# A change to a kernel

A Trainium2 kernel in raw Bass. Each change is traced through the code before it is run; then its result is given, and at the end why.

## The inputs

The reference program's inputs, by name, type and shape:

~~~text
x: float32 [1, 2048, 256]
ctx_1024: float32 [1, 1601, 256]
mask_BxSxS2_ik1: int32 [1, 2048, 1601]
L0_attn_wq: float32 [256, 256]
L0_attn_w_down: float32 [256, 128]
L0_attn_wk_up: float32 [128, 256]
L0_attn_wv_up: float32 [128, 256]
L0_attn_wo: float32 [256, 256]
L0_xattn_Wq: float32 [1024, 256]
L0_xattn_bq: float32 [1024]
L0_xattn_Wk: float32 [1024, 256]
L0_xattn_bk: float32 [1024]
L0_xattn_Wv: float32 [1024, 256]
L0_xattn_bv: float32 [1024]
L0_xattn_Wo: float32 [256, 1024]
L0_xattn_bo: float32 [256]
L0_ffn_weight: float32 [256, 256]
L0_ffn_ln_gamma: float32 [256]
L0_ffn_ln_beta: float32 [256]
~~~

## The kernel

This version passes the check below. Parts that the changes do not touch are left out, as marked.

~~~python
from contextlib import ExitStack
import concourse.bass as bass
from concourse import mybir
F32 = mybir.dt.float32
BF16 = mybir.dt.bfloat16
F32R = mybir.dt.float32r
I32 = mybir.dt.int32
U32 = mybir.dt.uint32
ALU = mybir.AluOpType
ACT = mybir.ActivationFunctionType
AX_X = mybir.AxisListType.X
ReduceOp = bass.bass_isa.ReduceOp
P = 128
T, E = 2048, 256
EC = E // P
H, D = 16, 16
HALF = D // 2
TILES = T // P
BLK = 512
NB = T // BLK
TPB = BLK // P
PAGE = 64
G = 4
NG = H // G
# ... lines 25 to 33 stand in the diff
STACK = SHIFTED + TPB
S2 = 1601
S2_TILES = -(-S2 // P)
S2_TAIL = S2 - (S2_TILES - 1) * P
DH = 1024
HC = DH // P
X_SCALE = float(DH) ** -0.5
X_FILL = -(2.0 ** 15) / X_SCALE
QB, FFN_EPS, FFN_LN_EPS = 128.0, 1e-5, 1e-3
# ... lines 43 to 68 stand in the diff
    return views
# ... lines 70 to 81 stand in the diff
        return ctx.enter_context(nc.sbuf_tensor(name, shape, dt))
# ... lines 83 to 105 stand in the diff
    w_lat = room[:, 512:512 + EC * P].rearrange("p (c e) -> p c e", c=EC)
    w_k, w_v, lat_t = room[:, 768:1024], room[:, 1024:1280], room[:, 1280:1280 + BLK]
    xn = attn
    stats = sb("stats", [P, TILES, 6])
# ... lines 110 to 114 left out
    warm = sb("warm", [P, P + BLK], F32R)
# ... lines 116 to 135 left out
    lat_ready = sem("lat_ready")
    lat_copied = sem("lat_copied")
    v_ready = sem("v_ready")
    v_copied = sem("v_copied")
# ... lines 140 to 155 stand in the diff
    s_ready = sem("s_ready")
    exp_done = sem("exp_done")
    pv_done = sem("pv_done")
    o_copied = sem("o_copied")
# ... lines 160 to 162 left out
    units = [max_units(b) for b in range(NB)]
    steps = [TPB * (b + 1) for b in range(NB)]
    order = [(b, g) for b in range(NB) for g in range(NG)]
    stream = []
    for k, (b, _) in enumerate(order):
# ... lines 168 to 171 left out
    def cut(k):
        if k + 2 >= len(order):
            return len(stream)
        b, g = order[k + 2]
        return stream.index(("unit", k + 2, 0)) + AHEAD[b][min(g, 1)] + 1
# ... lines 177 to 192 left out
        for at, (what, kk, n) in enumerate(parts[k + 1]):
# ... lines 194 to 196 left out
    def index(b, g):
        return g + NG * b
    def first_col(b, s):
        return max(0, s - TPB * b) * P
    def following(b, g):
        if g + 1 < NG:
            return b, g + 1
        return (b + 1, 0) if b + 1 < NB else None
    def groups(b, body):
        for g in range(NG):
            body(b, g)
    with nc.Block() as block:
        @block.sync
        def _(sp):
            x_tiles = io["x"].rearrange("(t p) e -> p t e", p=P)
            for tb in range(NB):
                tiles = slice(tb * TPB, (tb + 1) * TPB)
# ... lines 214 to 256 stand in the diff
                    src = io[source].rearrange("(c p) e -> p c e", p=P)[:, first:last, :]
                    sp.dma_start(into[name][:, :, 0:E], src).then_inc(prefetched, 16)
                sp.dma_start(into["ctx_t"], io["ctxT"].rearrange("(c p) s -> p c s", p=P)).then_inc(prefetched, 16)
                with nc.allow_non_contiguous_dma(reason="bias vectors by partition"):
                    for name, source in (("cw_q", "bq"), ("b_k", "bk"), ("b_v", "bv")):
                        src = io[source].rearrange("(c p o) -> p c o", p=P, o=1)
# ... lines 263 to 271 stand in the diff
            nc.gpsimd.memset(minus_half[:, :], -0.5).then_inc(const_ready, 1)
            nc.gpsimd.memset(eps[:, :], LN_EPS).then_inc(const_ready, 1)
            nc.gpsimd.memset(v_all[:, :, :, D:VW], 1.0).then_inc(const_ready, 1)
            pool.wait_ge(const_ready, 3)
            def norm(tb):
                tiles = slice(tb * TPB, (tb + 1) * TPB)
# ... lines 278 to 280 left out
                nc.gpsimd.tensor_tensor(rstd[:, tiles], var[:, tiles], minus_half[:, :], ALU.pow)\
                    .then_inc(rstd_done, 1)
            def rotate(tb):
                for u in range(4):
# ... lines 285 to 309 stand in the diff
                for k in range(TPB):
                    nc.vector.bn_stats(out=stats[:, tb * TPB + k, :], in_=x[:, tb * TPB + k, :])\
                        .then_inc(stats_done, 1)
# ... lines 313 to 315 left out
            def norm(tb):
                dve.wait_ge(rstd_done, tb + 1)
                for k in range(TPB):
                    t = tb * TPB + k
                    nc.vector.tensor_scalar(xn[:, t, :], x[:, t, :], mv[:, t, 0:1], rstd[:, t:t + 1],
                                            ALU.subtract, ALU.mult).then_inc(xn_ready, 1)
            def turn_by_angle(tb, s):
                dve.wait_ge(qk_ready, tb * 2 + s + 1)
                even, odd = qk_bank[s]
                for u, a, b in ((2 * s, cos, sin), (2 * s + 1, sin, cos)):
                    if tb:
                        dve.wait_ge(rot_done, (tb - 1) * 4 + u + 1)
                    nc.vector.tensor_tensor(prod_a[:, u, :], even, a[:, tb, :], ALU.mult).then_inc(prod_done, 1)
# ... lines 329 to 346 stand in the diff
            dve.wait_ge(x_loaded[1], 16)
            measure(1)
            norm(0)
            for tb in range(NB):
                if tb + 2 < NB:
                    dve.wait_ge(x_loaded[tb + 2], 16)
                    measure(tb + 2)
                if tb == 0:
# ... lines 355 to 367 stand in the diff
                    dve.wait_ge(m_ready, at + 1)
                    if what == "unit":
# ... lines 370 to 377 stand in the diff
                        if n == len(units[b]) - 1:
# ... lines 379 to 392 stand in the diff
                            dve.wait_ge(out_done, index(b, g))
                        view = bank.rearrange("p (r h w) -> p r h w", r=TPB, h=G)
                        nc.vector.reciprocal(rsum[:, :, :], view[:, :, :, D]).then_inc(rsum_done, 1)
                        dve.wait_ge(rsum_done, index(b, g) + 1)
                        dst = attn[:, TPB * b:TPB * (b + 1), g * G * D:(g + 1) * G * D]
                        nc.vector.tensor_tensor(dst.rearrange("p r (h d) -> p r h d", h=G), view[:, :, :, 0:D],
                                                rsum[:, :, :].unsqueeze(3).to_broadcast([P, TPB, G, D]),
                                                ALU.mult).then_inc(out_done, 1)
                        dve.wait_ge(out_done, index(b, g) + 1)
# ... lines 402 to 407 left out
        def _(act):
            nc.scalar.dma_start(w_q, io["wq"].rearrange("(c p) e -> p c e", p=P)).then_inc(w_loaded, 16)
            nc.scalar.dma_start(w_lat, io["w_down"].rearrange("(c p) e -> p c e", p=P)).then_inc(w_loaded, 16)
            nc.scalar.dma_start(w_k, io["wk_up"]).then_inc(w_loaded, 16)
            nc.scalar.dma_start(w_v, io["wv_up"]).then_inc(w_loaded, 16)
            for tb in range(NB):
                for name, tile in (("cos", cos), ("sin", sin)):
                    src = bass.AP(io[name].tensor, tb * BLK, [[T, HALF], [0, H], [1, BLK]])
                    nc.scalar.dma_start(tile[:, tb, :], src).then_inc(rope_loaded[tb], 16)
            def take(tb):
                for c in range(EC):
# ... lines 419 to 422 left out
                    nc.scalar.activation(xn_t[:, tb % 2, c, :], x_bank[c], ACT.Copy).then_inc(xt_copied, 1)
            def latent(tb):
                act.wait_ge(lat_ready, tb + 1)
                if tb:
                    act.wait_ge(qk_ready, tb * 2)
                    act.wait_ge(v_ready, tb * 2)
                nc.scalar.activation(lat_t, lat_bank, ACT.Copy).then_inc(lat_copied, 1)
            def values(tb, k):
                act.wait_ge(v_ready, tb * 2 + k + 1)
# ... lines 432 to 443 stand in the diff
                if tb + 1 < NB:
# ... lines 445 to 463 stand in the diff
                if n >= 2:
                    act.wait_ge(pv_done, n - 1)
                for h in range(G):
                    act.wait_ge(s_ready, n * G + h + 1)
# ... lines 468 to 487 stand in the diff
        @block.tensor
        def _(pe):
            def turn(tb):
# ... lines 491 to 498 left out
            def queries(tb):
                pe.wait_ge(xt_copied, tb * EC + EC)
                if tb:
                    pe.wait_ge(prod_done, tb * 8 - 4)
# ... lines 503 to 514 left out
            def keys(tb):
                pe.wait_ge(lat_copied, tb + 1)
                if tb:
                    pe.wait_ge(prod_done, tb * 8)
# ... lines 519 to 522 left out
            def values(tb):
                if tb:
                    pe.wait_ge(v_copied, tb * 2)
                for k in range(TPB):
                    last = nc.tensor.matmul(v_bank[k // 2][:, (k % 2) * E:(k % 2 + 1) * E],
                                            lat_t[:, k * P:(k + 1) * P], w_v, start=True, stop=True)
                    if k % 2:
                        last.then_inc(v_ready, 1)
            def maxima(entries):
                for what, b, g, n, at, since_last, bank in entries:
# ... lines 533 to 547 stand in the diff
                            last = nc.tensor.transpose(bank[:, r * P:(r + 1) * P], out_t[:, g, r * P:(r + 1) * P],
                                                       ident[:, :])
                        last.then_inc(m_ready, 1)
                        pe.wait_ge(m_ready, at + 1)
                        pe.sem_inc(o_turned, 1)
            def scores(b, g, s, h):
                n = s_base(b, g) + s
# ... lines 555 to 564 stand in the diff
                pe.wait_ge(exp_done, n * G + G)
                if s == 0:
                    pe.wait_ge(o_copied, index(b, g))
                for h in range(G):
                    last = nc.tensor.matmul(o_bank[32 * h:32 * h + VW, col:BLK], v_all[:, s, g * G + h, :],
                                            probs[:, s % 2, h, col:BLK], start=s == 0, stop=s == steps[b] - 1)
                last.then_inc(pv_done, 1)
            def group(b, g):
                entries = list(entries_of(b, g))
                pairs = [((b, g), s) for s in range(1, steps[b])]
                if following(b, g):
                    pairs.append((following(b, g), 0))
                weights = [BLK - first_col(where[0], s) for where, s in pairs]
                done = 0
                for i, (where, s) in enumerate(pairs):
                    if s == 0:
# ... lines 581 to 587 stand in the diff
                        maxima(entries[done:int(due)])
                        done = max(done, int(due))
                    weigh(b, g, s - 1 if s else steps[b] - 1)
# ... lines 591 to 593 left out
                if not following(b, g):
                    weigh(b, g, steps[b] - 1)
            pe.wait_ge(warm_ready, 1)
            for n in range(24):
                half = slice(n % 2 * 64, n % 2 * 64 + 54)
# ... lines 599 to 606 left out
            for tb in range(NB):
                if tb + 1 < NB:
                    turn(tb + 1)
                keys(tb)
                values(tb)
                if tb + 1 < NB:
                    latents(tb + 1)
                    queries(tb + 1)
# ... lines 615 to 625 stand in the diff
                if b + 1 < NB:
                    stack_in(b + 1)
                groups(b, group)
            maxima(entries_of(NB, 0))
def fold(nc, ctx, io, keep, psum):
    def sb(name, shape, dt=F32):
        return ctx.enter_context(nc.sbuf_tensor(name, shape, dt))
    def sem(name):
        return ctx.enter_context(nc.semaphore(name))
# ... lines 635 to 641 stand in the diff
    b_o = sb("b_o", [P, E])
    w_vo, ones = keep["w_vo"], keep["ones"]
    row_w = sb("row_w", [P, E + 1])
# ... lines 645 to 649 left out
    attn_t = sb("attn_t", [P, EC, BLK])
# ... lines 651 to 695 left out
    with nc.Block() as block:
        @block.sync
        def _(sp):
            sp.dma_start(b_o[:, :], bass.AP(io["bo"].tensor, 0, [[0, P], [1, E]])).then_inc(b_o_loaded, 16)
            sp.dma_start(ffn_w[:, :, :], io["ffn_w"].rearrange("(c p) e -> p c e", p=P)).then_inc(ffn_w_loaded, 16)
# ... lines 701 to 704 left out
            for h in range(2):
                sp.dma_start(keep["mask"][:, h, :], masks[h]).then_inc(keep["mask_loaded"][h], 16)
        @block.gpsimd
        def _(pool):
            nc.gpsimd.memset(eps[:, :], LN_EPS).then_inc(set_done, 1)
            nc.gpsimd.memset(minus_half[:, :], -0.5).then_inc(set_done, 1)
            nc.gpsimd.memset(ones[:, :], 1.0).then_inc(ones_set, 1)
# ... lines 712 to 725 left out
        def _(dve):
# ... lines 727 to 732 left out
            def norm(tb):
# ... lines 734 to 744 left out
                for k in range(TPB):
                    nc.vector.tensor_scalar(xn[:, k, :], x[:, tb * TPB + k, :], mv[:, k, 0:1], rstd[:, k:k + 1],
                                            ALU.subtract, ALU.mult).then_inc(xn_ready, 1)
# ... lines 748 to 779 left out
            nc.vector.tensor_tensor(w_tern[:, :, :], above[:, :, :], ffn_w[:, :, :], ALU.subtract).then_inc(tern_step, 1)
        @block.scalar
        def _(act):
            def take(n):
                act.wait_ge(w_ready, n + 1)
                bank = w_bank[n % 2]
                dst = {2: w_qk[:, 0, :], 3: w_qk[:, 1, :], 4: w_vo[:, 0, :], 5: w_vo[:, 1, :], 6: bias_c[:, :]}[n]
                last = nc.scalar.activation(dst, bank[:, 0:EC if n == 6 else E], ACT.Copy)
                last.then_inc(w_copied, 1)
            def turn_attn(tb):
                act.wait_ge(y_ready, tb * 2)
                for c in range(EC):
                    act.wait_ge(a_ready, tb * EC + c + 1)
                    nc.scalar.activation(attn_t[:, c, :], a_bank[c], ACT.Copy).then_inc(a_copied, 1)
            def turn_norm(tb):
                for c in range(EC):
                    act.wait_ge(n_ready, in_n.index(("norm", tb)) * EC + c + 1)
                    nc.scalar.activation(x2_t[:, c, tb, :], n_bank[c], ACT.Copy).then_inc(n_copied, 1)
            def query(tb):
                act.wait_ge(n_ready, in_n.index(("query", tb)) * EC + EC)
# ... lines 800 to 803 left out
            steps = {"turn": turn_attn, "norm": turn_norm, "query": query,
# ... lines 805 to 809 left out
        def _(pe):
# ... lines 811 to 814 left out
            def job(n):
# ... lines 816 to 819 left out
                bank, c = w_bank[n % 2], n % 2
# ... lines 821 to 854 left out
            def normed(tb):
                pe.wait_ge(xn_ready, tb * TPB + TPB)
                pe.wait_ge(n_copied, in_n.index(("norm", tb)) * EC)
# ... lines 858 to 862 left out
            def query(tb):
                pe.wait_ge(n_copied, in_n.index(("query", tb)) * EC)
# ... lines 865 to 870 left out
            def total(_):
# ... lines 872 to 874 left out
                nc.tensor.matmul(sum_at, ones[:, :], abs_sum[:, :], start=True, stop=True).then_inc(abs_everywhere, 1)
            steps = {"turn": turn, "output": output, "norm": normed, "query": query, "job": job, "sum": total}
            for what, n in ORDER:
                steps[what](n)
def cross(nc, ctx, io, keep, psum):
    def sb(name, shape, dt=F32):
        return ctx.enter_context(nc.sbuf_tensor(name, shape, dt))
    def sem(name):
        return ctx.enter_context(nc.semaphore(name))
    x, ident = keep["x"], keep["ident"]
    ctx_t, v_out = keep["ctx_t"], keep["v_out"]
# ... lines 886 to 888 left out
    zeros = sb("zeros_s2", [P, S2])
# ... lines 890 to 909 left out
    NCH = len(CHUNKS)
# ... lines 911 to 918 left out
    v_ready = sem("v_ready3")
# ... lines 920 to 954 left out
    with nc.Block() as block:
        @block.sync
        def _(sp):
            masks = io["mask"].rearrange("(t p) s -> t p s", p=P)
            with sp.Fori(0, PAIRS - 1) as k:
                for h in range(2):
                    sp.wait_ge(e_taken, 2 * k + h + 1)
                    sp.dma_start(mask[:, h, :], masks[2 * k + (h + 2)]).then_inc(mask_loaded[h], 16)
        @block.gpsimd
        def _(pool):
            nc.gpsimd.memset(zeros[:, :], 0.0).then_inc(set_done, 1)
# ... lines 966 to 984 left out
            def finish(i):
# ... lines 986 to 988 left out
                if isinstance(i, int):
                    row = x3[:, i, :]
                else:
                    row = x3[:, bass.ds(i, 1), :].rearrange("p o e -> p (o e)")
                nc.gpsimd.tensor_tensor(row, zg[:, :], beta[:, :], ALU.add).then_inc(xn3_done, 1)
# ... lines 994 to 1011 left out
        def _(dve):
# ... lines 1013 to 1023 left out
            def scale_row(i):
# ... lines 1025 to 1027 left out
                nc.vector.tensor_scalar(z[:, :], x[:, i, :], mv[:, 0:1], scale[:, :],
                                        ALU.subtract, ALU.mult).then_inc(z_done, 1)
# ... lines 1030 to 1033 left out
            def body(i, h, last):
                for n, (j, m) in enumerate(CHUNKS):
                    if n % 2:
                        rows = P if n < NCH - 1 else S2_TAIL
                        dve.wait_ge(y_ready, i)
                        dve.wait_ge(t_ready, i * NCH + n + 1)
                        nc.vector.tensor_copy(p_t[0:rows, j:j + m, :].rearrange("p j q -> p (j q)"),
                                              t_bank[n % 3][0:rows, 0:m * P]).then_inc(t_copied_v, 1)
# ... lines 1042 to 1066 left out
        def _(act):
            def prepare(i, h):
                act.wait_ge(e_ready, i - 1)
                src = queries[:, :, :, :].rearrange("p c b t -> p c (b t)")[:, :, bass.ds(i * P, P)]
                nc.scalar.activation(qc_t[:, h, :, :], src, ACT.Copy).then_inc(qc_copied, 1)
# ... lines 1072 to 1075 left out
            def body(i, h, last):
                if not isinstance(i, int) or i + 2 < TILES:
                    prepare(i + 2, h)
                for n, (j, m) in enumerate(CHUNKS):
                    if n % 2 == 0:
                        act.wait_ge(y_ready, i)
                        act.wait_ge(t_ready, i * NCH + n + 1)
                        nc.scalar.activation(p_t[:, j:j + m, :].rearrange("p j q -> p (j q)"),
                                             t_bank[n % 3][:, 0:m * P], ACT.Copy).then_inc(t_copied_a, 1)
# ... lines 1085 to 1087 left out
            for h in range(2):
                src = queries[:, :, 0, h * P:(h + 1) * P]
                nc.scalar.activation(qc_t[:, h, :, :], src, ACT.Copy).then_inc(qc_copied, 1)
            for n, tiles in enumerate(V_JOBS):
                act.wait_ge(v_ready, n + 1)
                for m, j in enumerate(tiles):
                    rows = keys_of(j)
# ... lines 1095 to 1099 left out
            for tb in range(NB):
                for c in range(EC):
                    act.wait_ge(x3_turned, tb * EC + c + 1)
                    nc.scalar.activation(x3_t[:, c, tb, :], x_bank[tb][c], ACT.Copy).then_inc(x3_copied, 1)
        @block.tensor
        def _(pe):
# ... lines 1106 to 1114 left out
            def body(i, h, last):
# ... lines 1116 to 1118 left out
                for n, (j0, m) in enumerate(CHUNKS):
                    if n == 3:
                        pe.wait_ge(t_copied_a, i * (NCH - NCH // 2) + 1)
                    for j in range(j0, j0 + m):
                        keys = P if j < S2_TILES - 1 else S2_TAIL
# ... lines 1124 to 1127 left out
                for n, (j0, m) in enumerate(CHUNKS):
# ... lines 1129 to 1132 left out
                    for j in range(j0, j0 + m):
                        keys = P if j < S2_TILES - 1 else S2_TAIL
# ... lines 1135 to 1138 left out
            for n, tiles in enumerate(V_JOBS):
# ... lines 1140 to 1146 left out
                last.then_inc(v_ready, 1)
# ... lines 1148 to 1162 left out
def feed(nc, ctx, io, keep, psum):
    def sb(name, shape, dt=F32):
        return ctx.enter_context(nc.sbuf_tensor(name, shape, dt))
    def sem(name):
        return ctx.enter_context(nc.semaphore(name))
# ... lines 1168 to 1170 left out
    ones, ident = keep["ones"], keep["ident"]
# ... lines 1172 to 1189 left out
    with nc.Block() as block:
        @block.sync
        def _(sp):
            out = io["out"].rearrange("(b t p) e -> b p t e", p=P, t=TPB)
            for tb in range(NB):
                sp.wait_ge(y_added, tb * TPB + TPB)
                sp.dma_start(out[tb], y[:, tb % 2, :, :]).then_inc(y_sent[tb % 2], 16)
            for n in range(2):
                sp.wait_ge(y_sent[n], 16 * NB // 2)
        @block.vector
        def _(dve):
# ... lines 1201 to 1230 left out
        def _(act):
# ... lines 1232 to 1238 left out
        def _(pe):
            pe.wait_ge(top_done, 1)
            nc.tensor.transpose(top_row, top[:, :], ident[:, :]).then_inc(top_turned, 1)
            pe.wait_ge(top_found, 1)
            nc.tensor.matmul(top_all, ones[0:1, :], top_1[:, :], start=True, stop=True).then_inc(top_everywhere, 1)
# ... lines 1244 to 1254 left out
def build(nc, io):
    with ExitStack() as outer:
        def sb(name, shape, dt=F32):
            return outer.enter_context(nc.sbuf_tensor(name, shape, dt))
        psum = outer.enter_context(nc.psum_tensor("psum", [P, 8 * BLK], F32))
        keep = {"x": sb("x_sb", [P, TILES, E]), "ident": sb("ident", [P, P])}
        with ExitStack() as own:
# ... lines 1262 to 1280 stand in the diff
            keep["mask"] = sbo("mask", [P, 2, S2], I32)
            keep["gamma_row"] = sbo("gamma_row", [P, E])
            keep["beta_row"] = sbo("beta_row", [P, E])
            keep["mask_loaded"] = [own.enter_context(nc.semaphore(f"mask_loaded{n}")) for n in range(2)]
            keep["rows_loaded"] = own.enter_context(nc.semaphore("rows_loaded"))
            keep["bias_c"] = sbo("bias_c", [P, EC])
            keep["v_out"] = sbo("v_out", [P, S2_TILES, E])
            keep["w_tern"] = sbo("w_tern", [P, EC, E])
            keep["beta"] = sbo("beta", [P, 1])
# ... lines 1290 to 1294 left out
            with ExitStack() as ctx:
                cross(nc, ctx, io, keep, psum)
            with ExitStack() as ctx:
                feed(nc, ctx, io, keep, psum)
def rope_tables():
    import numpy as np
    inv = 1.0 / 10000.0 ** (np.arange(0, D, 2, dtype=np.float32) / D)
    ang = np.outer(np.arange(T, dtype=np.float32), inv)
    return (np.ascontiguousarray(np.cos(ang).astype(np.float32).T),
            np.ascontiguousarray(np.sin(ang).astype(np.float32).T))
# ... lines 1305 to 1318 stand in the diff
           L0_xattn_Wq, L0_xattn_bq, L0_xattn_Wk, L0_xattn_bk, L0_xattn_Wv, L0_xattn_bv, L0_xattn_Wo, L0_xattn_bo,
           L0_ffn_weight, L0_ffn_ln_gamma, L0_ffn_ln_beta):
    import numpy as np
# ... lines 1322 to 1325 left out
    arrays = {
        "x": np.asarray(x)[0], "wq": even_then_odd(L0_attn_wq), "w_down": L0_attn_w_down,
        "wk_up": even_then_odd(L0_attn_wk_up),
        "wv_up": L0_attn_wv_up, "wo": L0_attn_wo, "cos": cos, "sin": sin,
        "ctxT": np.asarray(ctx_1024)[0].T, "mask": np.asarray(mask_BxSxS2_ik1)[0],
        "Wq": L0_xattn_Wq, "Wk": L0_xattn_Wk, "Wv": L0_xattn_Wv, "WoT": np.asarray(L0_xattn_Wo).T,
        "bq": L0_xattn_bq, "bk": L0_xattn_bk, "bv": L0_xattn_bv, "bo": L0_xattn_bo,
        "ident": np.eye(P, dtype=np.float32), "q_extra": q_extra, "k_extra": k_extra,
        "ffn_w": L0_ffn_weight, "gamma": L0_ffn_ln_gamma, "beta": L0_ffn_ln_beta,
    }
    arrays = {name: np.ascontiguousarray(a) for name, a in arrays.items()}
# ... lines 1337 to 1343 stand in the diff
    return got.results[0]["out"].reshape(1, T, E)
~~~

## The check

Each version is built for the chip and then run in the instruction-level simulator with its race detector on. The run must end, and the outputs must be finite and agree with the reference within bounds. A version can fail by a data race, a semaphore race, a deadlock, NaN or inf, wrong values, a read of memory that it has not written, or a refusal by the build. The simulator fills memory that was never written with NaN and refuses most reads of bytes that still belong to an earlier tile.

## Change 1, to the kernel above

~~~diff
--- before.py
+++ after.py
@@ -25,9 +25,13 @@
 VW = D + 1
 LN_EPS = 1e-5
 ATTN_SCALE = float(D) ** -0.5
-Q_PIECES = [0, 0, 0, 1, 1, 2]
-K_PIECES = [0, 1, 2, 0, 1, 0]
+Q_PIECES = [0, 0, 1]
+K_PIECES = [0, 1, 0]
+PIECES = 2
 COPIES = len(Q_PIECES)
+PAR = 2
+HP = H // PAR
+ROOM = P // PAR
 TERM_ROWS = D * COPIES
 SHIFT_ROWS = 2
 SHIFTED = TERM_ROWS + SHIFT_ROWS
@@ -43,26 +47,29 @@
 def banks(psum, first, n=1):
     return psum[:, first * BLK:(first + n) * BLK]
 def load_piece(dma, io, rows, s, b, n, loaded):
-    row = H * BLK
     piece = io["pieces"][s, b, n]
     for j in copies((Q_PIECES, K_PIECES)[s], n):
-        src = bass.AP(piece.tensor, piece.offset, [[row, D], [1, row]])
-        dst = rows[j:TERM_ROWS:COPIES, :, :].rearrange("p h t -> p (h t)")
-        dma.dma_start(dst, src).then_inc(loaded, 16)
+        for par in range(PAR):
+            src = bass.AP(piece.tensor, piece.offset + par * HP * BLK, [[H * BLK, D], [1, HP * BLK]]).bitcast(F32R)
+            at = par * ROOM
+            dst = rows[at + j:at + TERM_ROWS:COPIES, :, :].rearrange("p h t -> p (h t)")
+            dma.dma_start(dst, src).then_inc(loaded, 16)
 def copies(order_of, n):
     return [j for j, m in enumerate(order_of) if m == n]
 def load_extra_rows(dma, io, q_rows, k_rows, loaded):
     for name, rows in (("q_extra", q_rows), ("k_extra", k_rows)):
         table = io[name]
-        src = bass.AP(table.tensor, 0, [[BLK, STACK - TERM_ROWS], [0, H], [1, BLK]]).bitcast(BF16)
-        dma.dma_start(rows[TERM_ROWS:STACK, :, :], src).then_inc(loaded, 16)
+        src = bass.AP(table.tensor, 0, [[BLK, STACK - TERM_ROWS], [0, HP], [1, BLK]]).bitcast(F32R)
+        for par in range(PAR):
+            at = par * ROOM
+            dma.dma_start(rows[at + TERM_ROWS:at + STACK, :, :], src).then_inc(loaded, 16)
 def front_views(q_stacks):
     room = (("cw_q", HC, E + 1), ("wo", EC, E), ("b_k", HC, 1), ("b_v", HC, 1), ("cw_o", 5, E)), \
            (("cw_k", HC, E), ("cw_v", HC, E)), \
            (("ctx_t", EC, S2), ("cw_o_rest", HC - 5, E))
     views = {}
-    for stack, names in zip(q_stacks, room):
-        flat, at = stack[:, :, :].rearrange("p h t -> p (h t)").bitcast(F32), 0
+    for stack, names in zip(q_stacks[:NB - 1], room):
+        flat, at = stack[:, :, :].rearrange("p h t -> p (h t)"), 0
         for name, chunks, width in names:
             views[name] = flat[:, at:at + chunks * width].rearrange("p (c e) -> p c e", c=chunks)
             at += chunks * width
@@ -70,12 +77,14 @@
 TURN_LAG = 3
 AHEAD = [(10, 10), (14, 14), (18, 18), (24, 24)]
 def max_units(b):
-    units = [[(h, r, c, BLK, 0)] for c in range(b) for r in range(TPB) for h in range(G)]
+    heads = [(par, n) for n in range(G // PAR) for par in reversed(range(PAR))]
+    units = [[(par, n, r, c, BLK, 0)] for c in range(b) for r in range(TPB) for par, n in heads]
     for r in range(TPB):
         keys = P * (r + 1)
-        per = BLK // keys
-        per = per if G % per == 0 else 1
-        units += [[(h + n, r, b, keys, n * keys) for n in range(per)] for h in range(0, G, per)]
+        if G // PAR * keys <= BLK:
+            units += [[(par, n, r, b, keys, n * keys) for n in range(G // PAR)] for par in reversed(range(PAR))]
+        else:
+            units += [[(par, n, r, b, keys, 0)] for par, n in heads]
     return units
 def self_attention(nc, ctx, io, keep, psum):
     def sb(name, shape, dt=F32):
@@ -83,23 +92,22 @@
     def sem(name):
         return ctx.enter_context(nc.semaphore(name))
     x, ident, v_all, attn = keep["x"], keep["ident"], keep["v_all"], keep["attn"]
-    q_stack, k_stack = keep["q_stack"], keep["k_stack"]
+    q_stack, k_stack, q_room = keep["q_stack"], keep["k_stack"], keep["q_room"]
     probs = sb("probs", [P, 2, G, BLK])
     out_t = sb("out_t", [P, NG, BLK])
     part_max = sb("part_max", [P, G, TPB, NB])
     neg_max = sb("neg_max", [P, G * TPB])
-    shift = sb("shift", [G * TPB, SHIFT_ROWS, P], BF16)
+    neg_parts = sb("neg_parts", [P, PAR, SHIFT_ROWS, G // PAR * TPB], F32R)
+    shift = sb("shift", [PAR * SHIFT_ROWS * G // PAR * TPB, P], F32R)
     rsum = sb("rsum", [P, TPB, G])
     def whole(tile):
         return tile[:, :, :].rearrange("p h t -> p (h t)")
     half = 4 * BLK
-    rot, rest = (whole(q_stack[2]).bitcast(F32)[:, n * half:(n + 1) * half].rearrange("p (u t) -> p u t", u=4)
-                 for n in range(2))
-    prod_a, prod_b = (whole(q_stack[3]).bitcast(F32)[:, n * half:(n + 1) * half].rearrange("p (u t) -> p u t", u=4)
+    rot = whole(q_room[2])[:, 0:half].rearrange("p (u t) -> p u t", u=4)
+    xn_t = whole(q_room[2])[:, half:2 * half].rearrange("p (r c t) -> p r c t", r=2, c=EC)
+    prod_a, prod_b = (whole(q_room[3])[:, n * half:(n + 1) * half].rearrange("p (u t) -> p u t", u=4)
                       for n in range(2))
-    piece = [whole((k_stack[2], k_stack[2], k_stack[3])[n])[:, n % 2 * 2 * half:(n % 2 + 1) * 2 * half]
-             .rearrange("p (r u t) -> p r u t", r=2, u=4) for n in range(3)]
-    xn_t = whole(k_stack[3]).bitcast(F32)[:, half:2 * half].rearrange("p (r c t) -> p r c t", r=2, c=EC)
+    piece = [whole(k_stack[2 + n]).rearrange("p (r u t) -> p r u t", r=2, u=4) for n in range(PIECES)]
     cos, sin = (probs[:, n, :, :] for n in range(2))
     room = out_t[:, :, :].rearrange("p g t -> p (g t)")
     w_q = room[:, 0:EC * E].rearrange("p (c e) -> p c e", c=EC)
@@ -140,16 +148,15 @@
     qk_ready = sem("qk_ready")
     prod_done = sem("prod_done")
     rot_done = sem("rot_done")
-    rest_done = sem("rest_done")
-    piece_done = [sem(f"piece_done{n}") for n in range(3)]
-    piece_done_k = sem("piece_done_k")
-    piece_sent = [sem(f"piece_sent{n}") for n in range(3)]
+    piece_done = [sem(f"piece_done{n}") for n in range(PIECES)]
+    piece_sent = [[sem(f"piece_sent{n}{r}") for r in range(2)] for n in range(PIECES)]
     stack_loaded = [sem(f"stack_loaded{b}") for b in range(NB)]
     extra_loaded = [sem(f"extra_loaded{b}") for b in range(NB)]
     o_cleared = sem("o_cleared")
     m_ready = sem("m_ready")
     m_read = sem("m_read")
     neg_max_done = sem("neg_max_done")
+    neg_parts_done = sem("neg_parts_done")
     shift_done = sem("shift_done")
     shift_sent = sem("shift_sent")
     prefetched = sem("prefetched")
@@ -214,43 +221,16 @@
                 sp.dma_start(x[:, tiles, :], x_tiles[:, tiles, :]).then_inc(x_loaded[tb], 16)
                 if tb == 0:
                     sp.dma_start(ident[:, :], io["ident"]).then_inc(ident_loaded, 16)
-            for b in range(2):
-                load_extra_rows(sp, io, q_stack[b], k_stack[b], extra_loaded[b])
             def send(tb, n):
                 for s in range(2):
-                    if n == 2:
-                        sp.wait_ge((piece_done[2], piece_done_k)[s], tb * 2 + 2)
-                    else:
-                        sp.wait_ge(piece_done[n], tb * 4 + 2 * s + 2)
+                    sp.wait_ge(piece_done[n], tb * 4 + 2 * s + 2)
                     sp.dma_start(io["pieces"][s, tb, n].rearrange("u p t -> p u t"),
-                                 piece[n][:, tb % 2, 2 * s:2 * s + 2, :]).then_inc(piece_sent[n], 16)
-            def load(tb, n, which=(0, 1)):
-                sp.wait_ge(piece_sent[n], 32 * (tb + 1))
-                for s in which:
-                    load_piece(sp, io, (q_stack, k_stack)[s][tb], s, tb, n, stack_loaded[tb])
-            for tb in range(2):
-                send(tb, 0)
-                send(tb, 1)
-                load(tb, 0)
-                send(tb, 2)
-                load(tb, 1)
-                load(tb, 2)
-            for tb in range(2, NB):
-                for n in range(3):
+                                 piece[n][:, tb % 2, 2 * s:2 * s + 2, :].bitcast(F32)).then_inc(piece_sent[n][tb % 2], 16)
+            for tb in range(NB):
+                for n in range(PIECES):
                     send(tb, n)
-            sp.wait_ge(prod_done, 8 * NB)
-            sp.wait_ge(v_ready, 2 * NB)
-            for n in range(3):
-                sp.wait_ge(piece_sent[n], 32 * NB)
-            for b in range(2, NB):
-                load_extra_rows(sp, io, q_stack[b], k_stack[b], extra_loaded[b])
-            late = [(b, n, (s,)) for b in range(2, NB) for n, s in ((0, 0), (0, 1), (1, 0), (1, 1), (2, 0), (2, 1))]
-            for k in range(2 * NG):
-                sp.wait_ge(shift_sent, 16 * SHIFT_ROWS * (k + 1))
-                for b, n, which in late[len(late) * k // (2 * NG):len(late) * (k + 1) // (2 * NG)]:
-                    load(b, n, which)
             def prefetch():
-                into = front_views(keep["q_stack"])
+                into = front_views(keep["q_room"])
                 for name, source, first, last in (("wo", "wo", 0, EC), ("cw_q", "Wq", 0, HC), ("cw_k", "Wk", 0, HC),
                                                   ("cw_v", "Wv", 0, HC), ("cw_o", "WoT", 0, 5),
                                                   ("cw_o_rest", "WoT", 5, HC)):
@@ -263,9 +243,9 @@
                         dst = into[name][:, :, E:E + 1] if name == "cw_q" else into[name]
                         sp.dma_start(dst, src).then_inc(prefetched, 16)
             sp.wait_ge(pv_done, s_base(NB - 1, 0))
-            sp.wait_ge(shift_sent, 16 * SHIFT_ROWS * (NG * (NB - 1) + 2))
+            sp.wait_ge(shift_sent, 16 * PAR * (NG * (NB - 1) + 2))
             prefetch()
-            sp.wait_ge(shift_sent, 16 * SHIFT_ROWS * NG * NB)
+            sp.wait_ge(shift_sent, 16 * PAR * NG * NB)
             sp.wait_ge(prefetched, 16 * 10)
         @block.gpsimd
         def _(pool):
@@ -285,25 +265,48 @@
                     pool.wait_ge(prod_done, tb * 8 + 2 * u + 2)
                     if tb:
                         pool.wait_ge(piece_done[0], (tb - 1) * 4 + u + 1)
-                        pool.wait_ge(rest_done, (tb - 1) * 4 + u + 1)
+                        pool.wait_ge(piece_done[1], (tb - 1) * 4 + u + 1)
                     op = ALU.add if u % 2 else ALU.subtract
                     nc.gpsimd.tensor_tensor(rot[:, u, :], prod_a[:, u, :], prod_b[:, u, :], op).then_inc(rot_done, 1)
-            def last_piece(tb):
-                if tb >= 2:
-                    pool.wait_ge(piece_sent[2], 32 * (tb - 1))
-                for u in range(2):
-                    pool.wait_ge(rest_done, tb * 4 + u + 1)
-                    pool.wait_ge(piece_done[1], tb * 4 + u + 1)
-                    nc.gpsimd.tensor_tensor(piece[2][:, tb % 2, u, :], rest[:, u, :], piece[1][:, tb % 2, u, :],
-                                            ALU.subtract).then_inc(piece_done[2], 1)
+            def load(tb, n, which=(0, 1)):
+                pool.wait_ge(piece_sent[n][tb % 2], 32 * (tb // 2 + 1))
+                for s in which:
+                    load_piece(nc.gpsimd, io, (q_stack, k_stack)[s][tb], s, tb, n, stack_loaded[tb])
+            def send_shift(b, g):
+                pool.wait_ge(shift_done, index(b, g) + 1)
+                half, own = G // PAR, SHIFT_ROWS * G // PAR * TPB
+                for par in range(PAR):
+                    at = par * ROOM + TERM_ROWS
+                    dst = q_stack[b][at:at + SHIFT_ROWS, g * half:(g + 1) * half, :]
+                    src = shift[par * own:(par + 1) * own, :]
+                    nc.gpsimd.dma_start(dst, src).then_inc(shift_sent, 16)
             norm(0)
             norm(1)
             norm(2)
+            for b in range(2):
+                load_extra_rows(nc.gpsimd, io, q_stack[b], k_stack[b], extra_loaded[b])
             for tb in range(NB):
                 rotate(tb)
-                last_piece(tb)
                 if tb == 0:
                     norm(3)
+                if tb:
+                    for n in range(PIECES):
+                        if tb < NB - 1:
+                            load(tb - 1, n)
+            pool.wait_ge(prod_done, 8 * NB)
+            pool.wait_ge(v_ready, 2 * NB)
+            for n in range(PIECES):
+                for r in range(2):
+                    pool.wait_ge(piece_sent[n][r], 16 * NB)
+            for b in range(2, NB):
+                load_extra_rows(nc.gpsimd, io, q_stack[b], k_stack[b], extra_loaded[b])
+            late = [(b, n, (s,)) for b in range(2, NB) for n in range(PIECES) for s in range(2)]
+            for k, (b, g) in enumerate(order):
+                send_shift(b, g)
+                if k < 2 * NG:
+                    pool.wait_ge(shift_sent, 16 * PAR * (k + 1))
+                    for into, n, which in late[len(late) * k // (2 * NG):len(late) * (k + 1) // (2 * NG)]:
+                        load(into, n, which)
         @block.vector
         def _(dve):
             def measure(tb):
@@ -329,18 +332,12 @@
                     nc.vector.tensor_tensor(prod_b[:, u, :], odd, b[:, tb, :], ALU.mult).then_inc(prod_done, 1)
             def remainder(tb):
                 for u in range(4):
-                    if tb and u < 2:
-                        dve.wait_ge(piece_done[2], (tb - 1) * 2 + u + 1)
+                    if tb >= 2 and u == 0:
+                        dve.wait_ge(piece_sent[1][tb % 2], 32 * (tb // 2))
                     dve.wait_ge(piece_done[0], tb * 4 + u + 1)
-                    nc.vector.tensor_tensor(rest[:, u, :], rot[:, u, :], piece[0][:, tb % 2, u, :],
-                                            ALU.subtract).then_inc(rest_done, 1)
-            def last_piece(tb):
-                for u in (2, 3):
-                    dve.wait_ge(piece_done[1], tb * 4 + u + 1)
-                    if tb >= 2:
-                        dve.wait_ge(piece_sent[2], 32 * (tb - 1))
-                    nc.vector.tensor_tensor(piece[2][:, tb % 2, u, :], rest[:, u, :], piece[1][:, tb % 2, u, :],
-                                            ALU.subtract).then_inc(piece_done_k, 1)
+                    nc.vector.tensor_tensor(piece[1][:, tb % 2, u, :], rot[:, u, :],
+                                            piece[0][:, tb % 2, u, :].bitcast(F32), ALU.subtract)\
+                        .then_inc(piece_done[1], 1)
             nc.vector.memset(warm[:, :].bitcast(F32), 0.5).then_inc(warm_ready, 1)
             dve.wait_ge(x_loaded[0], 16)
             measure(0)
@@ -355,13 +352,10 @@
                     norm(1)
                 dve.wait_ge(rope_loaded[tb], 32)
                 turn_by_angle(tb, 0)
-                if tb:
-                    last_piece(tb - 1)
                 turn_by_angle(tb, 1)
                 remainder(tb)
                 if tb + 2 < NB:
                     norm(tb + 2)
-            last_piece(NB - 1)
             nc.vector.memset(o_bank, 0.0).then_inc(o_cleared, 1)
             def maxima(entries):
                 for what, b, g, n, at, _, bank in entries:
@@ -370,8 +364,8 @@
                         if n == 0:
                             dve.wait_ge(neg_max_done, index(b, g))
                         unit = units[b][n]
-                        h, r, c, keys, _ = unit[0]
-                        m = len(unit)
+                        par, at_h, r, c, keys, _ = unit[0]
+                        m, h = len(unit), par * (G // PAR) + at_h
                         src = bank[:, 0:m * keys].rearrange("p (m k) -> p m k", m=m)
                         nc.vector.tensor_reduce(part_max[:, h:h + m, r, c:c + 1], src, axis=AX_X,
                                                 op=ALU.max).then_inc(m_read, 1)
@@ -379,14 +373,17 @@
                             dve.wait_ge(m_read, at + 1)
                             nc.vector.tensor_reduce(neg_max[:, :], part_max[:, :, :, 0:b + 1], axis=AX_X, op=ALU.max,
                                                     negate=True).then_inc(neg_max_done, 1)
+                            dve.wait_ge(neg_max_done, index(b, g) + 1)
+                            whole_max = neg_max[:, :].rearrange("p (v q) -> p v q", v=PAR)
+                            nc.vector.tensor_copy(neg_parts[:, :, 0, :], whole_max).then_inc(neg_parts_done, 1)
+                            dve.wait_ge(neg_parts_done, index(b, g) * 2 + 1)
+                            nc.vector.tensor_tensor(neg_parts[:, :, 1, :], whole_max,
+                                                    neg_parts[:, :, 0, :].bitcast(F32), ALU.subtract)\
+                                .then_inc(neg_parts_done, 1)
                     elif what == "turn":
-                        dve.wait_ge(shift_sent, index(b, g) * 16 * SHIFT_ROWS)
-                        rows = bank[0:G * TPB, 0:P]
-                        nc.vector.tensor_copy(shift[:, 0, :], rows).then_inc(shift_done, 1)
-                        dve.wait_ge(shift_done, index(b, g) * 2 + 1)
-                        nc.vector.tensor_tensor(shift[:, 1, :], rows, shift[:, 0, :],
-                                                ALU.subtract).then_inc(shift_done, 1)
-                        dve.wait_ge(shift_done, index(b, g) * 2 + 2)
+                        dve.wait_ge(shift_sent, index(b, g) * 16 * PAR)
+                        nc.vector.tensor_copy(shift[:, :], bank[0:shift.shape[0], 0:P]).then_inc(shift_done, 1)
+                        dve.wait_ge(shift_done, index(b, g) + 1)
                         dve.sem_inc(m_read, 1)
                     else:
                         if index(b, g):
@@ -432,12 +429,11 @@
                 src = v_bank[k].rearrange("p (n h d) -> p n h d", n=2, h=H)
                 first = tb * TPB + 2 * k
                 nc.scalar.activation(v_all[:, first:first + 2, :, 0:D], src, ACT.Copy).then_inc(v_copied, 1)
-            def cut(tb, n, u):
-                src, made = ((rot, rot_done), (rest, rest_done))[n]
+            def cut(tb, u):
                 if tb >= 2 and u == 0:
-                    act.wait_ge(piece_sent[n], 32 * (tb - 1))
-                act.wait_ge(made, tb * 4 + u + 1)
-                nc.scalar.activation(piece[n][:, tb % 2, u, :], src[:, u, :], ACT.Copy).then_inc(piece_done[n], 1)
+                    act.wait_ge(piece_sent[0][tb % 2], 32 * (tb // 2))
+                act.wait_ge(rot_done, tb * 4 + u + 1)
+                nc.scalar.activation(piece[0][:, tb % 2, u, :], rot[:, u, :], ACT.Copy).then_inc(piece_done[0], 1)
             take(0)
             latent(0)
             for tb in range(NB):
@@ -445,19 +441,12 @@
                     take(tb + 1)
                 values(tb, 0)
                 values(tb, 1)
-                cut(tb, 0, 0)
-                cut(tb, 0, 1)
+                cut(tb, 0)
+                cut(tb, 1)
                 if tb + 1 < NB:
                     latent(tb + 1)
-                cut(tb, 0, 2)
-                cut(tb, 0, 3)
-                for u in range(4):
-                    cut(tb, 1, u)
-            def send_shift(b, g):
-                act.wait_ge(shift_done, index(b, g) * 2 + 2)
-                for n in range(SHIFT_ROWS):
-                    dst = q_stack[b][TERM_ROWS + n:TERM_ROWS + n + 1, g * G:(g + 1) * G, :]
-                    nc.scalar.dma_start(dst, shift[:, n, :]).then_inc(shift_sent, 16)
+                cut(tb, 2)
+                cut(tb, 3)
             def step(b, g, s):
                 n = s_base(b, g) + s
                 col = first_col(b, s)
@@ -468,20 +457,14 @@
                     nc.scalar.activation(probs[:, s % 2, h, col:BLK], s_bank[h][:, col:BLK], ACT.Exp,
                                          scale=ATTN_SCALE).then_inc(exp_done, 1)
             def group(b, g):
-                late = g >= (NG - 2 if b == NB - 1 else NG - 1)
                 for s in range(1, steps[b]):
-                    if s == steps[b] - 2 and not late:
-                        send_shift(*following(b, g))
                     step(b, g, s)
                 if following(b, g):
-                    if late:
-                        send_shift(*following(b, g))
                     step(*following(b, g), 0)
                 act.wait_ge(pv_done, s_base(b, g) + steps[b])
                 if b:
                     act.wait_ge(o_turned, index(b, g) - NG + 1)
                 nc.scalar.activation(out_t[:, g, :], o_bank, ACT.Copy).then_inc(o_copied, 1)
-            send_shift(0, 0)
             step(0, 0, 0)
             for b in range(NB):
                 groups(b, group)
@@ -533,15 +516,16 @@
                     if since_last is not None:
                         pe.wait_ge(m_read, at + (1 - since_last))
                     if what == "unit":
-                        for h, r, c, keys, col in units[b][n]:
-                            out = bank[:, col:col + keys]
-                            rows = STACK if c == b else TERM_ROWS
-                            last = nc.tensor.matmul(out, q_stack[b][0:rows, g * G + h, r * P:(r + 1) * P],
-                                                    k_stack[c][0:rows, g * G + h, 0:keys], start=True, stop=True)
+                        for par, at_h, r, c, keys, col in units[b][n]:
+                            out, h = bank[:, col:col + keys], g * (G // PAR) + at_h
+                            rows = slice(par * ROOM, par * ROOM + (STACK if c == b else TERM_ROWS))
+                            last = nc.tensor.matmul(out, q_stack[b][rows, h, r * P:(r + 1) * P],
+                                                    k_stack[c][rows, h, 0:keys], start=True, stop=True)
                         last.then_inc(m_ready, 1)
                     elif what == "turn":
-                        pe.wait_ge(neg_max_done, index(b, g) + 1)
-                        nc.tensor.transpose(bank[0:G * TPB, 0:P], neg_max[:, :], ident[:, :]).then_inc(m_ready, 1)
+                        pe.wait_ge(neg_parts_done, index(b, g) * 2 + 2)
+                        parts_in = neg_parts[:, :, :, :].bitcast(F32).rearrange("p v n q -> p (v n q)")
+                        nc.tensor.transpose(bank[0:shift.shape[0], 0:P], parts_in, ident[:, :]).then_inc(m_ready, 1)
                     else:
                         pe.wait_ge(o_copied, index(b, g) + 1)
                         for r in range(TPB):
@@ -555,10 +539,11 @@
                 col = first_col(b, s)
                 if n:
                     pe.wait_ge(exp_done, (n - 1) * G + h + 1)
-                rows = STACK if s >= TPB * b else SHIFTED
+                rows = slice(h % PAR * ROOM, h % PAR * ROOM + (STACK if s >= TPB * b else SHIFTED))
+                at = g * (G // PAR) + h // PAR
                 nc.tensor.matmul(s_bank[h][:, col:BLK],
-                                 k_stack[s // TPB][0:rows, g * G + h, (s % TPB) * P:(s % TPB + 1) * P],
-                                 q_stack[b][0:rows, g * G + h, col:BLK], start=True, stop=True).then_inc(s_ready, 1)
+                                 k_stack[s // TPB][rows, at, (s % TPB) * P:(s % TPB + 1) * P],
+                                 q_stack[b][rows, at, col:BLK], start=True, stop=True).then_inc(s_ready, 1)
             def weigh(b, g, s):
                 n = s_base(b, g) + s
                 col = first_col(b, s)
@@ -581,7 +566,7 @@
                         due = max([done] + [n + 1 for n, e in enumerate(entries) if e[0] == "turn"])
                         maxima(entries[done:due])
                         done = due
-                        pe.wait_ge(shift_sent, (index(*where) + 1) * 16 * SHIFT_ROWS)
+                        pe.wait_ge(shift_sent, (index(*where) + 1) * 16 * PAR)
                     for h in range(G):
                         scores(*where, s, h)
                         due = len(entries) * (sum(weights[:i]) + weights[i] * (h + 1) / (G + 1)) // sum(weights)
@@ -615,11 +600,11 @@
             pe.wait_ge(o_cleared, 1)
             pe.wait_ge(v_copied, 2 * NB)
             def stack_in(b):
-                pe.wait_ge(extra_loaded[b], 32)
-                pe.wait_ge(stack_loaded[b], 16 * 2 * COPIES)
+                pe.wait_ge(extra_loaded[b], 32 * PAR)
+                pe.wait_ge(stack_loaded[b], 16 * 2 * PAR * COPIES)
             stack_in(0)
             maxima(entries_of(0, -1))
-            pe.wait_ge(shift_sent, 16 * SHIFT_ROWS)
+            pe.wait_ge(shift_sent, 16 * PAR)
             for h in range(G):
                 scores(0, 0, 0, h)
             for b in range(NB):
@@ -635,7 +620,7 @@
     x, attn, ident = keep["x"], keep["attn"], keep["ident"]
     ctx_t, w_qk, bias_c, v_out = keep["ctx_t"], keep["w_qk"], keep["bias_c"], keep["v_out"]
     x2_t, row_fill, w_tern = keep["x2_t"], keep["row_fill"], keep["w_tern"]
-    front = front_views(keep["q_stack"])
+    front = front_views(keep["q_room"])
     wo, cw_q, cw_k, cw_v = (front[name] for name in ("wo", "cw_q", "cw_k", "cw_v"))
     cw_o = [front["cw_o"][:, e, :] if e < 5 else front["cw_o_rest"][:, e - 5, :] for e in range(HC)]
     b_k, b_v = front["b_k"][:, :, 0], front["b_v"][:, :, 0]
@@ -1262,19 +1247,23 @@
             def sbo(name, shape, dt=F32):
                 return own.enter_context(nc.sbuf_tensor(name, shape, dt))
             keep["attn"] = sbo("attn", [P, TILES, E])
-            first_stacks = [sbo(f"q_stack{b}", [P, H, BLK], BF16) for b in range(NB - 1)]
+            with ExitStack() as same_place:
+                keep["q_room"] = [same_place.enter_context(nc.sbuf_tensor(f"q_room{b}", [P, HP, BLK], F32))
+                                  for b in range(NB - 1)]
+            first_stacks = [sbo(f"q_stack{b}", [P, HP, BLK], F32R) for b in range(NB - 1)]
             with ExitStack() as early:
                 def sbe(name, shape, dt=F32):
                     return early.enter_context(nc.sbuf_tensor(name, shape, dt))
                 keep["v_all"] = sbe("v_all", [P, TILES, H, VW])
-                keep["q_stack"] = first_stacks + [sbe(f"q_stack{NB - 1}", [P, H, BLK], BF16)]
-                keep["k_stack"] = [sbe(f"k_stack{b}", [P, H, BLK], BF16) for b in range(NB)]
+                with ExitStack() as same_place:
+                    keep["q_room"].append(same_place.enter_context(nc.sbuf_tensor("q_room3", [P, HP, BLK], F32)))
+                keep["q_stack"] = first_stacks + [sbe(f"q_stack{NB - 1}", [P, HP, BLK], F32R)]
+                keep["k_stack"] = [sbe(f"k_stack{b}", [P, HP, BLK], F32R) for b in range(NB)]
                 with ExitStack() as ctx:
                     self_attention(nc, ctx, io, keep, psum)
-            keep["q_stack"] = first_stacks
             keep["x2_t"] = sbo("x2_t", [P, EC, NB, BLK])
             keep["row_fill"] = sbo("row_fill", [P, TILES])
-            keep["ctx_t"] = front_views(keep["q_stack"])["ctx_t"]
+            keep["ctx_t"] = front_views(keep["q_room"])["ctx_t"]
             keep["w_qk"] = sbo("w_qk", [P, EC, E])
             keep["w_vo"] = sbo("w_vo", [P, EC, E])
             keep["ones"] = sbo("ones", [P, P])
@@ -1305,14 +1294,14 @@
 def even_then_odd(w):
     import numpy as np
     w = np.asarray(w)
-    return w.reshape(w.shape[0], H, HALF, 2).transpose(0, 3, 2, 1).reshape(w.shape)
+    return w.reshape(w.shape[0], HP, PAR, HALF, 2).transpose(0, 4, 3, 2, 1).reshape(w.shape)
 def extra_rows():
     import numpy as np
-    ones, big = 0x3F80, 0xF149
-    q, k = np.zeros((STACK - TERM_ROWS, BLK), np.uint16), np.zeros((STACK - TERM_ROWS, BLK), np.uint16)
-    k[:SHIFT_ROWS] = ones
+    big = np.float32(-2.0 ** 100)
+    q, k = np.zeros((STACK - TERM_ROWS, BLK), np.float32), np.zeros((STACK - TERM_ROWS, BLK), np.float32)
+    k[:SHIFT_ROWS] = 1.0
     for r in range(TPB):
-        q[SHIFT_ROWS + r, r * P:r * P + PAGE] = ones
+        q[SHIFT_ROWS + r, r * P:r * P + PAGE] = 1.0
         k[SHIFT_ROWS + r, r * P + PAGE:(r + 1) * P] = big
     return q, k
 def kernel(x, ctx_1024, mask_BxSxS2_ik1, L0_attn_wq, L0_attn_w_down, L0_attn_wk_up, L0_attn_wv_up, L0_attn_wo,
@@ -1337,7 +1326,7 @@
     nc = bacc.Bacc("TRN2", target_bir_lowering=False, num_devices=1)
     io = {name: nc.dram_tensor("in_" + name, a.shape, mybir.dt.from_np(a.dtype), kind="ExternalInput").ap()
           for name, a in arrays.items()}
-    io["pieces"] = nc.dram_tensor("pieces", (2, NB, 3, 2, P, BLK), BF16, kind="Internal").ap()
+    io["pieces"] = nc.dram_tensor("pieces", (2, NB, PIECES, 2, P, BLK), F32, kind="Internal").ap()
     io["out"] = nc.dram_tensor("out", (T, E), F32, kind="ExternalOutput").ap()
     build(nc, io)
     got = run_bass_kernel_spmd(nc, [{"in_" + name: a for name, a in arrays.items()}], core_ids=[0])
~~~

### Trace

1. The diff by hunk.
- Constants: three copies, two pieces, `PAR`=2, `HP`=8, `ROOM`=64; `TERM_ROWS`=48, `SHIFTED`=50, `STACK`=54.
- `load_piece`, `load_extra_rows`: two partition halves, F32R destinations; `front_views`: no bitcast, takes `q_stacks[:NB - 1]`.
- `max_units`: units by parity.
- Tiles: `neg_parts` added; `shift`, `rot`, `xn_t`, `prod_*`, `piece` moved.
- Semaphores: `rest_done` and `piece_done_k` gone; `piece_sent[n][r]` and `neg_parts_done` new.
- sync: loads removed. gpsimd: loads and `send_shift` added.
- vector: `remainder` makes piece 1, the maximum is split. scalar: `cut` of piece 0 only, no shift DMA.
- tensor: row slices, waits.
- build and host: `q_room` beside `q_stack`, weight order, extra rows, F32 `pieces`.

2. Head layout. `even_then_odd` gives columns (even/odd, 8, parity, 8), so a row is u*128 + i*16 + par*8 + hp, with head 2*hp+par. `load_piece` offsets by par*8*BLK and steps 16 rows for 16 trips, reading the eight heads of one parity. `scores` uses `h % PAR * ROOM` and `g * 2 + h // 2`: g=0, h=3 gives parity 1, slot 1, head 3. g=3, h=3 gives slot 7, head 15. `v_all` keeps natural order and `probs` is indexed by h. The mapping agrees.

3. Copies. Q uses 0,0,1 and K uses 0,1,0: the products are q0k0, q0k1, q1k0. Destination rows at+j to at+48 in steps of 3 are 16 rows; the last stack row is 64+53=117. Loads per stack are 2 sides * 3 copies * 2 halves = 12, so 192, equal to `16 * 2 * PAR * COPIES`. Extra rows: 4 DMAs, 64, equal to `32 * PAR`. Rows 48 to 53 and 112 to 117 come from those; no row read is unwritten.

4. Is every F32R DMA legal where it is issued? The Trainium skill's DMA page says a float32r destination always casts and that casting needs the GpSimd queue. `load_piece`, `load_extra_rows` and the shift write are all `nc.gpsimd.dma_start`. The remaining sync sends bitcast the piece to F32 and write F32 DRAM; prefetch writes F32 `q_room`. Hence no cast sits on a hardware queue.

5. Do the aliased names cover the same bytes? `q_room0..2` are taken, released, then `q_stack0..2` of equal 16 KiB size are taken with nothing between; `q_room3` likewise. If releases are stack-like, the addresses match. `front_views` needs 512+2056+8+8+1280=3864, 4096 and 3202+768=3970 of 4096 elements. The first three stacks stay held by `own` through the later phases.

6. Space. The stacks stay 16 KiB each and `shift` stays 512 bytes. Printed tiles in bytes: x 16384, ident 512, attn 16384, q and k stacks 131072, `v_all` 17408, `probs` 16384, `out_t` 8192, `warm` 2560, part_max 256, neg_max 64, shift 512, rsum 64, stats 384, `neg_parts` 128: 210304. The limit is about 208 KiB. Growth is 128 bytes; the unprinted small tiles are unchanged.

7. Piece handshake. tb=0: `rotate` raises `rot_done` to 4; `cut` makes `piece_done[0]` 4; `remainder` makes `piece_done[1]` 4. Each send adds 16, so `piece_sent[n][0]` reaches 32. At tb=2 `cut` and `remainder` wait for 32 on parity 0 before overwriting; at tb=3 parity 1 waits 32. The end value is 64, matching `16 * NB`. Can tb=2 sends fill the 32 early? They follow pieces that already waited for 32. `rotate(tb)` waits on both consumers of each `rot` slot, so the removed `rest_done` waits have a substitute.

8. Can the new gpsimd loads block the pipeline? Trip tb=1 does `rotate(1)` then waits `piece_sent[n][0]` >= 32, which needs block 0's sends and nothing that gpsimd issues behind this wait. `norm(3)` stands before `rotate(1)`, and its input `measure(3)` is at the head of the vector trip 1. Trip 2 loads block 1; trip 3 loads none. No cycle appears.

9. Late overwrite. Stacks 2 and 3 cover `rot`, `xn_t`, `prod_*` and pieces. Before `load_extra_rows` gpsimd waits `prod_done` 32, `v_ready` 8 and all four `piece_sent` at 64. Sent pieces imply finished reads of `rot`, hence finished `rotate` reads of the products. `prod_done` 32 implies the last query matmuls, which read `xn_t`; `v_ready` follows `latents(3)` in tensor order. Every old reader is closed.

10. Late loads: eight entries, one for each k=0..7. Block 2 is issued at k=0..3, block 3 at 4..7. `stack_in(2)` stands before `groups(1)`, when the turns for indices 0..4 have been issued, because each group ends with the next group's turn due. gpsimd therefore gets `shift_done` 4 without block 2. `stack_in(3)` needs indices up to 7, handled during `groups(1)`. No deadlock there.

11. Maximum path. `part_max` is indexed par*2+at_h. Vector writes `neg_parts` part 0, waits odd count, writes part 1; tensor waits for index*2+2. The transpose has 32 rows in (parity, part, head, r) order. `send_shift` writes rows [2, 2 heads, 512] from 16 rows of 128: 2048 elements each, same order. Vector waits `shift_sent` index*32 before reusing `shift`; the next `neg_parts` write follows the prior turn's `m_ready`. Extra-row DMAs land before the shift, through `stack_in`, `m_ready` and `shift_done`.

12. Row tiles. The Trainium skill's PSUM page warns that different row tiles writing one bank collide. Scores of alternating parity go to separate `s_bank[h]`. A packed unit holds one parity: r=0 gives 2 units, r=1 gives 2, r=2 and r=3 give 4 each, 12 in all. Units reuse a bank only after `m_read`. Bank rotation is in left-out lines, unchanged. `AHEAD` 10 now takes 10 of 12 units; the last two follow in the next slice and their turn comes later in the stream, still forced by `due`.

13. Values. The mask is -2^100 times 1, finite, and Exp gives 0. Two F32R parts replace three bf16 parts and the shift is again the sum of two parts. The skill does not give the F32R mantissa width, so the margin of accuracy is not proven.

14. Weighing. Counts, orderings and layouts close. The riskiest new access is the F32R extra-row DMA over `rot`, `xn_t` and the products, closed by `pool.wait_ge(piece_sent[n][r], 16 * NB)` with the two waits before it. Residual doubt rests on the alias through released tensors and on F32R accuracy. The forecast is a pass.

Verdict before the run: it passes the check (chance of passing: 76 in 100).

### Result

The version passed the check. It also gave the right result on a Trainium2 chip.

## Why change 1 passed

A near version failed with a semaphore race:

~~~text
SemaphoreRace: Pool (I-158) waits for semaphore $128 piece_sent0 >= 32, which can be met by SP (I-58) (incremented it to 16), SP (I-60) (incremented it to 32) and also by SP (I-60) (incremented it to 32), SP (I-66) (incremented it to 48): on hardware the wait may pass after either.
~~~

From that version to this one:

~~~diff
--- before.py
+++ after.py
@@ -150,5 +150,5 @@
     rot_done = sem("rot_done")
     piece_done = [sem(f"piece_done{n}") for n in range(PIECES)]
-    piece_sent = [sem(f"piece_sent{n}") for n in range(PIECES)]
+    piece_sent = [[sem(f"piece_sent{n}{r}") for r in range(2)] for n in range(PIECES)]
     stack_loaded = [sem(f"stack_loaded{b}") for b in range(NB)]
     extra_loaded = [sem(f"extra_loaded{b}") for b in range(NB)]
@@ -226,5 +226,5 @@
                     sp.wait_ge(piece_done[n], tb * 4 + 2 * s + 2)
                     sp.dma_start(io["pieces"][s, tb, n].rearrange("u p t -> p u t"),
-                                 piece[n][:, tb % 2, 2 * s:2 * s + 2, :].bitcast(F32)).then_inc(piece_sent[n], 16)
+                                 piece[n][:, tb % 2, 2 * s:2 * s + 2, :].bitcast(F32)).then_inc(piece_sent[n][tb % 2], 16)
             for tb in range(NB):
                 for n in range(PIECES):
@@ -270,5 +270,5 @@
                     nc.gpsimd.tensor_tensor(rot[:, u, :], prod_a[:, u, :], prod_b[:, u, :], op).then_inc(rot_done, 1)
             def load(tb, n, which=(0, 1)):
-                pool.wait_ge(piece_sent[n], 32 * (tb + 1))
+                pool.wait_ge(piece_sent[n][tb % 2], 32 * (tb // 2 + 1))
                 for s in which:
                     load_piece(nc.gpsimd, io, (q_stack, k_stack)[s][tb], s, tb, n, stack_loaded[tb])
@@ -297,5 +297,6 @@
             pool.wait_ge(v_ready, 2 * NB)
             for n in range(PIECES):
-                pool.wait_ge(piece_sent[n], 32 * NB)
+                for r in range(2):
+                    pool.wait_ge(piece_sent[n][r], 16 * NB)
             for b in range(2, NB):
                 load_extra_rows(nc.gpsimd, io, q_stack[b], k_stack[b], extra_loaded[b])
@@ -333,5 +334,5 @@
                 for u in range(4):
                     if tb >= 2 and u == 0:
-                        dve.wait_ge(piece_sent[1], 32 * (tb - 1))
+                        dve.wait_ge(piece_sent[1][tb % 2], 32 * (tb // 2))
                     dve.wait_ge(piece_done[0], tb * 4 + u + 1)
                     nc.vector.tensor_tensor(piece[1][:, tb % 2, u, :], rot[:, u, :],
@@ -431,5 +432,5 @@
             def cut(tb, u):
                 if tb >= 2 and u == 0:
-                    act.wait_ge(piece_sent[0], 32 * (tb - 1))
+                    act.wait_ge(piece_sent[0][tb % 2], 32 * (tb // 2))
                 act.wait_ge(rot_done, tb * 4 + u + 1)
                 nc.scalar.activation(piece[0][:, tb % 2, u, :], rot[:, u, :], ACT.Copy).then_inc(piece_done[0], 1)
~~~

The easiest place to break was the `piece_sent` handshake, because the loads moved from sync to gpsimd. In the starting kernel, sync itself ran `sp.wait_ge(piece_sent[n], 32 * (tb + 1))` for blocks 0 and 1 before it sent that piece of the next block. Now sync issues every send without such a wait, so sends of blocks 0 and 1 can be in flight together.

The near version counted both blocks on one semaphore. Its message names the Pool wait `piece_sent0 >= 32`, met by I-58 and I-60, or by I-60 and I-66. Likely I-58 and I-60 are block 0's two sends and I-66 is block 1's first; the message does not name blocks. The load could then read DRAM bytes that block 0 had not finished writing. Its waits in `cut` and `remainder`, `32 * (tb - 1)`, shared that count.

`.then_inc(piece_sent[n][tb % 2], 16)` separates neighbouring blocks. Block 2 returns to parity 0 only after `cut` or `remainder` waits for `32 * (tb // 2)` = 32, so both earlier sends have landed; block 3 does the same on parity 1. Load waits are 32, 32, 64, 64.

The deciding rule stands in the message and in the DMA skill page: increments from DMAs in flight on one semaphore can fill a wait meant for an earlier one.

The trace in hindsight. The forecast was right. Step 7 decided it: it took parity 0 to 32, asked "Can tb=2 sends fill the 32 early?", and closed this with the waits in `cut` and `remainder`. The near version's message confirms that this question mattered. The pass settles for this check the doubt of step 5 about names sharing released space and the doubt of step 13 about accuracy; the reported right result on a Trainium2 chip supports both there. Step 12 rested on left-out lines for the bank rotation, and step 6 on unprinted small tiles.

To carry over. When DMA waits move off the queue that issues the sends, check whether a later block's sends can be in flight on the same semaphore, and whether each reuse of a per-slot semaphore is gated on that slot's earlier full count.
